# A change to a kernel

A Trainium2 kernel in raw Bass. Each change is traced through the code before it is run; then its result is given, and at the end why.

## The inputs

From the reference program:

~~~python
kernel_name = 'mk_seq_preln_d1_jaxref_r8_3b5cac'
_drawn_inputs = setup_inputs
def setup_inputs(seed: int=0):
    np.random.seed(seed)
    _w = jnp.asarray
    def _L0_attn_setup():
        import jax, jax.numpy as jnp
        import numpy as np
        B, T, C, H = (2, 256, 128, 16)
        D = C // H
        def _alibi_slopes(n_heads):
            return 2.0 ** (-(8.0 / n_heads) * jnp.arange(1, n_heads + 1, dtype=jnp.float32))
        key = jax.random.key(seed)
        k1, k2, k3 = jax.random.split(key, 3)
        return {'x': jax.random.normal(k1, (B, T, C), dtype=jnp.float32), 'w_attn': jax.random.normal(k2, (C, 3 * C), dtype=jnp.float32) * 0.02, 'b_attn': jnp.zeros((3 * C,), dtype=jnp.float32), 'w_proj': jax.random.normal(k3, (C, C), dtype=jnp.float32) * 0.02, 'b_proj': jnp.zeros((C,), dtype=jnp.float32)}
    _L0_attn_in = _L0_attn_setup()
    def _L0_ffn_setup():
        import jax, jax.numpy as jnp
        import numpy as np
        TEMPERATURE = 0.5
        CAPACITY_FACTOR = 1.25
        TOP_K = 1
        key = jax.random.key(seed)
        ks = jax.random.split(key, 5)
        B, S, D, H, E = (4, 256, 128, 256, 8)
        s = 0.02
        return {'x': jax.random.normal(ks[0], (B, S, D), jnp.float32), 'gate_w': jax.random.normal(ks[1], (E, D), jnp.float32) * s, 'gate_b': jnp.zeros((E,), jnp.float32), 'rms_w': jnp.ones((E,), jnp.float32), 'w1': jax.random.normal(ks[2], (E, D, H), jnp.float32) * s, 'b1': jnp.zeros((E, H), jnp.float32), 'w2': jax.random.normal(ks[3], (E, H, D), jnp.float32) * s, 'b2': jnp.zeros((E, D), jnp.float32)}
    _L0_ffn_in = _L0_ffn_setup()
    _d = {'L0_attn_x': _L0_attn_in['x'], 'L0_attn_w_attn': _L0_attn_in['w_attn'], 'L0_attn_b_attn': _L0_attn_in['b_attn'], 'L0_attn_w_proj': _L0_attn_in['w_proj'], 'L0_attn_b_proj': _L0_attn_in['b_proj'], 'L0_ffn_gate_w': _L0_ffn_in['gate_w'], 'L0_ffn_gate_b': _L0_ffn_in['gate_b'], 'L0_ffn_rms_w': _L0_ffn_in['rms_w'], 'L0_ffn_w1': _L0_ffn_in['w1'], 'L0_ffn_b1': _L0_ffn_in['b1'], 'L0_ffn_w2': _L0_ffn_in['w2'], 'L0_ffn_b2': _L0_ffn_in['b2']}
    _x0 = _d['L0_attn_x']
    _d['L0_attn_x'] = jax.random.normal(jax.random.fold_in(jax.random.key(seed), 1), (4, 512, 128), dtype=_x0.dtype)
    del _x0
    return _d
def setup_inputs(seed=0):
    import zlib
    import numpy as np
    out = dict(_drawn_inputs(seed))
    spreads = {'L0_attn_b_attn': (0.0, 0.392),
     'L0_attn_b_proj': (0.0, 0.1),
     'L0_ffn_gate_b': (0.0, 0.8),
     'L0_ffn_rms_w': (1.0, 0.6),
     'L0_ffn_b1': (0.0, 0.1),
     'L0_ffn_b2': (0.0, 0.1)}
    factors = {'L0_attn_w_attn': 4.022, 'L0_ffn_gate_w': 8.0}
    for name, (base, spread) in spreads.items():
        noise = np.random.default_rng([zlib.crc32(name.encode()), seed]).standard_normal(out[name].shape)
        drawn = base * np.exp(spread * noise) if base else spread * noise
        out[name] = jnp.asarray(drawn.astype(out[name].dtype))
    for name, factor in factors.items():
        out[name] = (out[name] * factor).astype(out[name].dtype)
    return out
~~~

## The kernel

This version passes the check below. Parts that the changes do not touch are left out, as marked.

~~~python
from contextlib import ExitStack
from concourse import mybir
ALU = mybir.AluOpType
ACT = mybir.ActivationFunctionType
AX = mybir.AxisListType
F32 = mybir.dt.float32
F32R = mybir.dt.float32r
BF16 = mybir.dt.bfloat16
I32 = mybir.dt.int32
P = 128
QUADS = 4
QR = P // QUADS
# ... lines 13 to 20 left out
V_BANKS, A_BANKS = 3, 3
# ... lines 22 to 24 left out
MAX_ROWS = MAX_D * ROW_D + CONST_TERM
C_IDENT, C_MASK, C_KEY, C_QUERY, C_QUAD, C_CORNER = 0, 128, 640, 1152, 1156, 1160
PLACES = 16
EARLY_PLAN = {
    "max": (-1, 0, 2, 3, 4, 5, 6, 8, 9, 9, 11), "take_max": (12,),
# ... lines 30 to 37 stand in the diff
    "exp": (4, 5, 6, 7, 8, 9, 10, 10, 13, 15), "pv": (12, 15), "pv_last": (0,),
}
STAGES = {
    "y_low": (2, 14, 0), "y_high": (0, 4, 1), "y_norm": (0, 5, 1), "attention": (0, 7, 1),
    "z_norm": (0, 13, 1), "z": (0, 15, 1), "logits": (2, 4, 1), "route": (3, 4, 1), "gates": (3, 15, 1),
# ... lines 43 to 49 stand in the diff
TILES = (5, 1, 5, 5)
LAST_TILES = (2, 2, 4)
FFN1_AT = (1, 1, 2, 2, 4)
FFN2_AT = (4, 7, 9, 11, 14)
FFN_TAIL_AT, LOGITS_TAIL_AT = 4, 8
# ... lines 55 to 62 stand in the diff
    D = C // H
    NT = w2.shape[1]
    E = (columns.shape[1] - NT - 2) // 2
    TB = T // P
    SETS = H // QUADS
# ... lines 68 to 70 left out
    UNITS = len(EXP_UNITS)
# ... lines 72 to 75 left out
    assert C == P and T == 512 and D == 8 and NT == 16
    MAX_UNITS = [(3, (0,)), (2, (0,)), (3, (1,)), (2, (1,)), (1, (0, 1)), (3, (2,)), (2, (2,)),
                 (3, (3,)), (2, (3,)), (1, (2, 3)), (0, (0, 1, 2, 3))]
    KEY_BLOCKS = [[0], [1, 3], [2]]
    KIND_AT = [0, 512, 1024]
    PCOLS = 1280
    with ExitStack() as ctx:
        def sb(name, shape, dt=F32):
            return ctx.enter_context(nc.sbuf_tensor(name, shape, dt))
        def bank(name):
            return ctx.enter_context(nc.psum_tensor(name, [P, 512], F32))
        def sem(name):
            return ctx.enter_context(nc.semaphore(name))
        cst = sb("cst", [P, C_QUAD + QUADS])
        ident = cst[:, C_IDENT:C_IDENT + P]
        zeros = sb("zeros", [P, T])
        ident_bf = sb("ident_bf", [P, P], BF16)
# ... lines 93 to 97 left out
        w1_hi = sb("w1_hi", [P, NT * P], F32R)
        w1_lo = sb("w1_lo", [P, NT * P], F32R)
        w2_sb = sb("w2_sb", [P, NT, C])
        cols_sb = sb("cols_sb", [P, 2 * E + NT + 2])
        gate_sb = cols_sb[:, 0:E]
        b2_cols = cols_sb[:, E:2 * E]
        b1_cols = cols_sb[:, 2 * E:2 * E + NT]
        bq = cols_sb[:, 2 * E + NT:2 * E + NT + 1]
        bk = cols_sb[:, 2 * E + NT + 1:2 * E + NT + 2]
        gate_parts = sb("gate_parts", [P, 2 * E], F32R)
        rows_sb = sb("rows_sb", [P, 2 * C + 2 * E])
        bv_rows = rows_sb[:, 0:C]
        b_proj_rows = rows_sb[:, C:2 * C]
# ... lines 111 to 116 stand in the diff
        rstd1 = sb("rstd1", [P, TB])
        xn = sb("xn", [P, TB, C])
        xT_hi = sb("xT_hi", [P, T], F32R)
        xT_lo = sb("xT_lo", [P, T], F32R)
        q_full = sb("q_full", [P, T])
        k_full = sb("k_full", [P, T])
        q_hi = sb("q_hi", [P, T], F32R)
        q_lo = sb("q_lo", [P, T], F32R)
        k_hi = sb("k_hi", [P, T], F32R)
        k_lo = sb("k_lo", [P, T], F32R)
        q_stack = [sb(f"q_stack{i}", [P, SETS, T], F32R) for i in range(2)]
        k_stack = sb("k_stack", [P, SETS, QUADS, T], F32R)
# ... lines 129 to 134 left out
        unused = sb("unused", [P, V_BANKS, T], BF16)
# ... lines 136 to 138 left out
        corner = probs[:, 1, 0, 0:T]
        y_raw = sb("y_raw", [P, 2, T])
        rden = sb("rden", [P, 2, TB * QUADS, 2])
        y_norm = sb("y_norm", [P, TB * C])
        yT = sb("yT", [P, T])
        x_res = sb("x_res", [P, TB, C])
        xb_res = sb("xb_res", [P, TB, C])
        x2 = [sb(f"x2_{i}", [P, TB, C]) for i in range(2)]
# ... lines 147 to 159 left out
        gate = [sb(f"gate{i}", [P, TB]) for i in range(2)]
        hidden = sb("hidden", [P, HB, T])
        w1_sb = hidden[:, 0:NT * P // T, :].rearrange("p n t -> p (n t)")
        x_next = hidden[:, NT * P // T, :].rearrange("p (n c) -> p n c", n=TB)
        ffn_T = sb("ffn_T", [P, T])
        result = sb("result", [P, TB, C])
        v_ring = [bank(f"v_ring{i}") for i in range(V_BANKS)]
        a_ring = [bank(f"a_ring{i}") for i in range(A_BANKS)]
        pv_bank = bank("pv_bank")
        ffn_bank = bank("ffn_bank")
# ... lines 170 to 177 left out
        rows_loaded = sem("rows_loaded")
# ... lines 179 to 183 left out
        first_q_loaded = sem("first_q_loaded")
# ... lines 185 to 187 left out
        stored = sem("stored")
        wa_split = sem("wa_split")
        w1_split = sem("w1_split")
        w2_split = sem("w2_split")
        hidden_split = sem("hidden_split")
        v_const = sem("v_const")
# ... lines 194 to 199 stand in the diff
        e_filled = sem("e_filled")
        e_freed = sem("e_freed")
        g_filled = sem("g_filled")
        g_freed = sem("g_freed")
        dve_step = sem("dve_step")
# ... lines 205 to 208 left out
        q_split = sem("q_split")
        k_split = sem("k_split")
# ... lines 211 to 231 left out
        ffn2_done = sem("ffn2_done")
        b2_ready = sem("b2_ready")
        ffn_evacuated = sem("ffn_evacuated")
        result_ready = sem("result_ready")
        x_view = x.rearrange("b (n p) c -> b p n c", p=P)
        out_view = out.rearrange("b (n p) c -> b p n c", p=P)
# ... lines 238 to 267 left out
        def send_q(queue, g, part, s, loaded):
            queue.dma_start(q_stack[0][g::ROW_Q, s, :].bitcast(F32), part[s::SETS, :].bitcast(F32)).then_inc(loaded, 16)
        def inverse_sqrt(engine, settle, y, src, scale, eps, v, t, fused=False):
# ... lines 271 to 284 left out
        def _(sp):
            def load_x(b):
                if b >= 1:
                    sp.wait_ge(xn_ready, b)
                sp.dma_start(x_in[:], x_view[b]).then_inc(x_loaded, 16)
            def load_x_next():
                sp.dma_start(x_next, x_view[1]).then_inc(x_next_loaded, 16)
            def load_residual(b):
                if b >= 1:
                    sp.wait_ge(xb_ready, b)
                sp.dma_start(x_res[:], x_view[b]).then_inc(xres_loaded, 16)
            def load_q(b):
                if b >= 2:
                    sp.wait_ge(e_filled, UNITS * SETS * (b - 1))
                    sp.dma_start(q_stack[b % 2][MAX_ROWS:MAX_ROWS + 2 * ROW_D - CONST_TERM:ROW_Q, :, :].bitcast(F32),
                                 zeros[0:2 * QUADS * SETS, :]).then_inc(q_loaded, 16)
                if b == 1:
                    sp.wait_ge(q_const, SETS * (b + 1))
                for g, part in ((0, 0), (1, 0), (2, 1)):
                    sp.wait_ge(q_split, 2 * b + part + 1)
                    sp.dma_start(q_stack[b % 2][g::ROW_Q, :, :].bitcast(F32),
                                 (q_hi, q_lo)[part][:].bitcast(F32)).then_inc(q_loaded, 16)
            def load_rest_of_q(sets):
                sp.wait_ge(q_split, 2)
                for s in sets:
                    for g, part in ((0, q_hi), (1, q_hi), (2, q_lo)):
                        send_q(sp, g, part, s, q_loaded)
            def load_k(b, half, quads=range(QUADS)):
                if b == 0:
                    sp.wait_ge(k_const, QUADS * (half + 1))
                else:
                    sp.wait_ge(e_filled, UNITS * (SETS * (b - 1) + 2 * half + 2))
                sp.wait_ge(k_split, 2 * b + 1)
                for q in quads:
                    for g in (0, 2):
                        send_k(sp, k_hi, half, g, q, k_loaded[half][q])
            def load_max(b, s):
                sp.wait_ge(m_ready, SETS * b + s + 1)
                send_max(sp, MAX_ROWS, m_hi, b, s)
                if (b, s) != (0, 0):
                    send_max(sp, MAX_ROWS + ROW_D, m_lo, b, s)
            def store(b):
                sp.wait_ge(result_ready, b + 1)
                sp.dma_start(out_view[b], result[:]).then_inc(stored, 16)
            load_x(0)
            sp.dma_start(cst[:, C_KEY:], consts[:, C_KEY:C_CORNER]).then_inc(cst_loaded, 16)
            sp.dma_start(w_attn_sb[:], w_attn).then_inc(wa_loaded, 16)
            sp.dma_start(corner, consts[:, C_CORNER:]).then_inc(corner_loaded, 16)
            sp.dma_start(cst[:, C_MASK:C_KEY], consts[:, C_MASK:C_KEY]).then_inc(mask_loaded, 16)
            sp.dma_start(cols_sb[:], columns).then_inc(rows_loaded, 16)
            sp.dma_start(rows_sb[:], rows.to_broadcast([P, rows.shape[1]])).then_inc(rows_loaded, 16)
            load_x_next()
            sp.dma_start(w1_sb[:], w1).then_inc(w1_loaded, 16)
            load_k(0, 0, [0])
            sp.wait_ge(q_const, SETS)
# ... lines 340 to 345 stand in the diff
            load_max(0, 0)
            for b in range(B):
                for s in range(SETS):
                    if s == 0 and b >= 1:
# ... lines 350 to 353 left out
                    if s == 1 and b >= 2:
                        store(b - 2)
# ... lines 356 to 359 left out
                        load_max(*next_set(b, s))
                    if b == 0 and s == 0:
                        load_rest_of_q((SETS - 1,))
                        load_residual(0)
# ... lines 364 to 371 stand in the diff
                pool.tensor_copy(hi, src).then_inc(done, 1)
                pool.wait_ge(done, step + 1)
                pool.tensor_tensor(lo, src, hi.bitcast(F32), ALU.subtract).then_inc(done, 1)
            def split_low(b, part):
                full, hi, lo, parts, loads, count = (
                    (k_full, k_hi, k_lo, k_split, k_low_loaded[0] + k_low_loaded[1], K_LOW_LOADS * b),
                    (q_full, q_hi, q_lo, q_split, [q_loaded], q_count(b)))[part]
                pool.wait_ge(parts, 2 * b + 1)
                if b >= 1:
                    for loaded in loads:
                        pool.wait_ge(loaded, count)
# ... lines 383 to 386 left out
            def load_k_low(b, half):
# ... lines 388 to 391 left out
                pool.wait_ge(k_split, 2 * b + 2)
# ... lines 393 to 395 left out
            def settle(ins):
                steps[0] += 1
                ins.then_inc(pool_step, 1)
                pool.wait_ge(pool_step, steps[0])
            def x_rstd(b):
                pool.wait_ge(x_stats_ready, b + 1)
                inverse_sqrt(pool, settle, rstd1[:], mv1[:, :, 1], 1.0, EPS_LN, var[:, 0, :], var[:, 1, :])
                pool.sem_inc(x_rstd_ready, 1)
            def z_rstd(b):
                pool.wait_ge(z_stats_ready, b + 1)
                inverse_sqrt(pool, settle, rstd2[:], mv2[:, :, 1], 1.0, EPS_LN, var[:, 0, :], var[:, 1, :])
                pool.sem_inc(z_rstd_ready, 1)
# ... lines 408 to 412 left out
            def norm_logits(b):
                pool.wait_ge(square_ready, b + 1)
                inverse_sqrt(pool, settle, inverse_rms[:], mean_square[:], 1.0 / E, EPS_F32, var[:, 0, :], var[:, 1, :])
                settle(pool.tensor_tensor(lg2[:], lg[:], inverse_rms[:].unsqueeze(2).to_broadcast([P, TB, E]), ALU.mult))
                pool.tensor_tensor(lg[:], lg2[:], rms_rows.unsqueeze(1).to_broadcast([P, TB, E]),
                                   ALU.mult).then_inc(logits_normed, 1)
            pool.memset(zeros[:], 0.0).then_inc(zeros_set, 1)
            pool.wait_ge(zeros_set, 1)
            pool.affine_select(out=ident, in_=zeros[:, 0:P], compare_op=ALU.not_equal, fill=1.0, base=0,
                               pattern=[[1, P]], channel_multiplier=-1).then_inc(ident_set, 1)
            pool.affine_select(out=ident_bf[:], in_=zeros[:, 0:P], compare_op=ALU.not_equal, fill=1.0, base=0,
# ... lines 424 to 429 stand in the diff
                set_ones(v_ones[0], e)
            load_k_low(0, 0)
            load_k_low(0, 1)
            settle(pool.memset(v_ones[1][:], 0.0))
            for e in range(2):
                set_ones(v_ones[1], e)
            def residual(b):
# ... lines 437 to 439 left out
                pool.tensor_tensor(xb_res[:], x_res[:], b_proj_rows.unsqueeze(1).to_broadcast([P, TB, C]),
                                   ALU.add).then_inc(xb_ready, 1)
            for b in range(B):
                for s in range(SETS):
                    if b == 0 and s == 0:
                        pool.wait_ge(w1_loaded, 16)
                        split(w1_sb[:], w1_hi[:], w1_lo[:], w1_split, 0)
                        pool.wait_ge(rows_loaded, 32)
# ... lines 448 to 469 left out
        def _(act):
# ... lines 471 to 474 left out
            def exp_unit(b, s, unit):
# ... lines 476 to 480 left out
                cols = 128 * sum(TB - j for j in KEY_BLOCKS[kind])
# ... lines 482 to 489 left out
            def gelu_tile(b, m):
                n = NT * b + m
                act.wait_ge(g_filled, n + 1)
                if b == 0 and m == 0:
                    act.wait_ge(rows_loaded, 32)
                    act.wait_ge(w1_split, 2)
                if n >= HB:
                    act.wait_ge(ffn2_done, n - HB + 1)
                act.activation(hidden[:, n % HB, :], a_bank()[:], ACT.Gelu,
                               bias=b1_cols[:, m:m + 1]).then_inc(g_freed, 1)
            def evacuate_ffn(b):
                act.wait_ge(ffn2_done, NT * (b + 1))
                if b == 0:
                    act.wait_ge(b2_ready, 1)
                else:
                    act.wait_ge(result_ready, b)
                act.activation(ffn_T[:], ffn_bank[:], ACT.Identity, bias=b2_sum[:, 0:1]).then_inc(ffn_evacuated, 1)
            def gate_exponentials(b):
                act.wait_ge(gate_in, b + 1)
                act.activation(lge[:], lg2[:], ACT.Exp, scale=2.0).then_inc(gate_exp, 1)
            def split_high(b, part):
                full, hi, ready, parts, loads, count = (
                    (k_full, k_hi, k_ready, k_split, k_loaded[0] + k_loaded[1], K_LOADS * b),
                    (q_full, q_hi, q_ready, q_split, [q_loaded], q_count(b)))[part]
                act.wait_ge(ready, b)
                if b >= 1:
# ... lines 516 to 521 stand in the diff
                                   bias=cst[:, C_QUERY + s:C_QUERY + s + 1]).then_inc(q_const, 1)
            def k_constants(half, quads):
                for q in quads:
                    act.activation(k_stack[:, 2 * half:2 * half + 2, q, :],
                                   cst[:, C_KEY:C_KEY + T].unsqueeze(1).to_broadcast([P, 2, T]),
                                   ACT.Copy, scale=cst[:, C_QUAD + q:C_QUAD + q + 1]).then_inc(k_const, 1)
            act.wait_ge(zeros_set, 1)
            act.activation(lge[:], zeros[:, 0:TB * E].rearrange("p (n e) -> p n e", n=TB), ACT.Exp)
            act.wait_ge(cst_loaded, 16)
            k_constants(0, (0, 1))
            act.wait_ge(wa_loaded, 16)
            act.activation(w_attn_hi[:], w_attn_sb[:], ACT.Copy).then_inc(wa_split, 1)
# ... lines 534 to 547 stand in the diff
            send_max(act, MAX_ROWS + ROW_D, m_lo, 0, 0)
            for b in range(B):
                for s in range(SETS):
                    if s == 1 and b >= 2:
                        evacuate_ffn(b - 2)
                    fb, tiles = chunk(b, s)
                    for i, m in enumerate(tiles):
# ... lines 555 to 557 left out
                    if s == 0 and b >= 1 and not tiles:
# ... lines 559 to 561 left out
                    for unit in range(UNITS):
                        exp_unit(b, s, unit)
                        for stage, of in due(SCALAR_STAGES, b, s, unit, B):
                            if stage == "gates":
                                gate_exponentials(of)
# ... lines 567 to 569 left out
                                split_high(of, 1)
            evacuate_pv(B - 1, 1)
            for m in range(sum(LAST_TILES), NT):
                gelu_tile(B - 2, m)
            for m in range(NT):
# ... lines 575 to 583 stand in the diff
            a_uses = []
            def v_bank():
                n = uses[0]
                uses[0] += 1
                if n >= V_BANKS:
                    pe.wait_ge(v_freed, n - V_BANKS + 1)
                return v_ring[n % V_BANKS]
            def a_bank(freed, count):
                n = len(a_uses)
                a_uses.append((freed, count))
# ... lines 594 to 596 left out
            def split_product(dst, lhs, rhs):
                pe.matmul(dst, lhs[0], rhs[0], start=True, stop=False)
                pe.matmul(dst, lhs[0], rhs[1], start=False, stop=False)
                return pe.matmul(dst, lhs[1], rhs[0], start=False, stop=True)
            def idle_products(count):
                for _ in range(count):
                    pe.matmul(ffn_bank[:], unused[:, 0, 0:P], unused[:, 0, :], start=True, stop=True)
            def transpose_x(b):
                pe.wait_ge(xn_ready, b + 1)
                if b == 0:
                    pe.wait_ge(ident_set, 1)
                dst = v_bank()
                for n in range(TB):
                    last = pe.transpose(dst[:, n * P:(n + 1) * P], xn[:, n, :], ident)
                last.then_inc(v_filled, 1)
            def project_qk(b, part):
                pe.wait_ge(xT_ready, b + 1)
                if b == 0:
                    pe.wait_ge(wa_split, 2)
                cols = slice(part * C, (part + 1) * C)
                dst = v_bank()
                split_product(dst[:], (w_attn_hi[:, cols], w_attn_lo[:, cols]),
                              (xT_hi[:], xT_lo[:])).then_inc(v_filled, 1)
            def project_v(b):
                cols = slice(2 * C, 3 * C)
                dst = v_bank()
                for n in range(TB):
                    tok = slice(n * P, (n + 1) * P)
                    last = split_product(dst[:, tok], (xT_hi[:, tok], xT_lo[:, tok]),
                                         (w_attn_hi[:, cols], w_attn_lo[:, cols]))
                last.then_inc(v_filled, 1)
            def max_unit(b, s, k):
                if k == 0 and b < 2 and s == 0:
                    pe.wait_ge(q_const, SETS * (b + 1))
                if k == 0 and b == 0 and s % 2 == 0:
                    pe.wait_ge(k_const, QUADS * (s // 2 + 1))
                if k == 0 and b == 0 and s == 0:
                    pe.wait_ge(first_q_loaded, Q_LOADS)
# ... lines 635 to 642 left out
                cols = P * (n + 1)
                dst = v_bank()[:, 0:len(quads) * cols].rearrange("p (q t) -> p q t", t=cols)
                pe.matmul(dst, q_stack[b % 2][:, s, n * P:(n + 1) * P],
                          k_stack[:, s, quads[0]:quads[-1] + 1, 0:cols], start=True, stop=True).then_inc(v_filled, 1)
            def transpose_max(b, s):
                n = SETS * b + s
                pe.wait_ge(max_ready, n + 1)
                dst = v_bank()
                pe.transpose(dst[0:TB * QUADS, 0:P], row_max[:, n % 2, :], ident).then_inc(v_filled, 1)
            def exp_unit(b, s, k):
                n = SETS * b + s
                kind, quads = EXP_UNITS[k]
                if n == 0 and kind == 1:
                    pe.wait_ge(mask_ready, 2)
                if k == 0:
                    pe.wait_ge(m_loaded, 32 * (n + 1))
                dst = a_bank(e_freed, UNITS * n + k + 1)
                at = 0
                diagonals = []
                for q in quads:
                    for j in KEY_BLOCKS[kind]:
                        last = pe.matmul(dst[:, at:at + P * (TB - j)], k_stack[:, s, q, j * P:(j + 1) * P],
# ... lines 665 to 668 left out
                if kind == 0:
                    last.then_inc(e_filled, 1)
                    return
                blocks = len(diagonals)
                step = diagonals[-1]
# ... lines 674 to 676 left out
            def pv(b, s, kind):
# ... lines 678 to 691 left out
                for j in KEY_BLOCKS[kind]:
                    cols = P * (TB - j)
                    for q in range(QUADS):
                        last = pe.matmul(pv_bank[QR * q:QR * (q + 1), j * P:T], v_ones[b % 2][:, j, s, q, :],
# ... lines 696 to 699 left out
                if kind == KINDS - 1:
                    last.then_inc(pv_done, 1)
            def transpose_y(b, half):
                pe.wait_ge(pv_evacuated, 2 * b + half + 1)
                dst = v_bank()
                for n in range(TB):
                    last = pe.transpose(dst[:, n * P:(n + 1) * P], y_raw[:, half, n * P:(n + 1) * P], ident)
                last.then_inc(v_filled, 1)
            def transpose_y_norm(b):
                pe.wait_ge(y_norm_ready, 2 * (b + 1))
                dst = v_bank()
                for n in range(TB):
                    last = pe.transpose(dst[:, n * P:(n + 1) * P], y_norm[:, n * P:(n + 1) * P], ident)
                last.then_inc(v_filled, 1)
            def project_y(b):
# ... lines 715 to 717 left out
                dst = v_bank()
                for n in range(TB):
                    last = pe.matmul(dst[:, n * P:(n + 1) * P], yT[:, n * P:(n + 1) * P], w_proj_sb[:],
                                     start=True, stop=True)
                last.then_inc(v_filled, 1)
            def transpose_z(b):
                pe.wait_ge(z_ready, b + 1)
                dst = v_bank()
                for n in range(TB):
                    last = pe.transpose(dst[:, n * P:(n + 1) * P], z[:, n, :], ident)
                last.then_inc(v_filled, 1)
            def logits(b):
# ... lines 730 to 732 left out
                dst = v_bank()
                for n in range(TB):
# ... lines 735 to 737 left out
                    last = pe.matmul(sums, zT_lo[:, tok], gate_parts[:], start=False, stop=True)
                last.then_inc(v_filled, 1)
            def ffn1(b, m):
# ... lines 741 to 743 left out
                dst = a_bank(g_freed, n + 1)
                cols = slice(m * P, (m + 1) * P)
                split_product(dst[:], (w1_hi[:, cols], w1_lo[:, cols]), (zT_hi[:], zT_lo[:])).then_inc(g_filled, 1)
            def ffn2(b, m):
# ... lines 748 to 751 left out
                if b >= 1 and m == 0:
                    pe.wait_ge(ffn_evacuated, b)
                pe.matmul(ffn_bank[:], w2_sb[:, m, :], hidden[:, n % HB, :], start=(m == 0),
                          stop=(m == NT - 1)).then_inc(ffn2_done, 1)
            def ffn2_tail(m):
# ... lines 757 to 760 left out
                if m == 0:
                    pe.wait_ge(w2_split, 2)
                    pe.wait_ge(ffn_evacuated, b)
                pe.wait_ge(hidden_split, m + 1)
                cols, i = slice(m * C, (m + 1) * C), m % SPLIT_RING
                pe.matmul(ffn_bank[:], w2_hi[:, cols], hidden_hi[:, i, :], start=(m == 0), stop=False)
                pe.matmul(ffn_bank[:], w2_hi[:, cols], hidden_lo[:, i, :], start=False, stop=False)
                pe.matmul(ffn_bank[:], w2_lo[:, cols], hidden_hi[:, i, :], start=False,
                          stop=False).then_inc(ffn2_done, 1)
            def transpose_ffn(b):
                pe.wait_ge(ffn_evacuated, b + 1)
                dst = v_bank()
                for n in range(TB):
                    last = pe.transpose(dst[:, n * P:(n + 1) * P], ffn_T[:, n * P:(n + 1) * P], ident)
                last.then_inc(v_filled, 1)
            def side(b, s, k):
                for stage, of in due(STAGES, b, s, k, B):
# ... lines 778 to 793 left out
                    if stage == "q":
                        project_qk(of, 0)
                    if stage == "k":
                        project_qk(of, 1)
                    if stage == "v":
                        project_v(of)
                fb, tiles = chunk(b, s)
                for m, at in zip(tiles, FFN1_AT):
                    if k == at:
                        ffn1(fb, m)
                for m, at in zip(tiles, FFN2_AT):
                    if k == at:
                        ffn2(fb, m)
            pe.wait_ge(warm_set, 1)
            idle_products(18)
            transpose_x(0)
            idle_products(3)
# ... lines 811 to 823 stand in the diff
                        max_unit(*unit)
            for b in range(B):
                for s in range(SETS):
                    n = SETS * b + s
                    for k in range(PLACES):
# ... lines 829 to 831 left out
                        if planned(b, s, k, "take_max") and next_set(b, s)[0] < B:
                            transpose_max(*next_set(b, s))
                        for unit in planned(b, s, k, "exp"):
                            exp_unit(b, s, unit)
                        for kind in planned(b, s, k, "pv"):
                            pv(b, s, kind)
                        if planned(b, s, k, "pv_last") and n >= 1:
                            pv((n - 1) // SETS, (n - 1) % SETS, KINDS - 1)
            pv(B - 1, SETS - 1, KINDS - 1)
            tiles = range(sum(LAST_TILES), NT)
            for i, m in enumerate(tiles):
# ... lines 843 to 851 left out
            ffn2(B - 2, NT - 2)
            transpose_z(B - 1)
            ffn2(B - 2, NT - 1)
            for m in range(NT + FFN2_LAG):
                if m < NT:
                    ffn1(B - 1, m)
                if m == FFN_TAIL_AT:
                    transpose_ffn(B - 2)
                if m >= FFN2_LAG:
# ... lines 861 to 867 stand in the diff
            steps = [0]
            def v_bank():
                uses[0] += 1
                dve.wait_ge(v_filled, uses[0])
                return v_ring[(uses[0] - 1) % V_BANKS]
            def settle(ins):
                steps[0] += 1
                ins.then_inc(dve_step, 1)
                dve.wait_ge(dve_step, steps[0])
            def split(src, hi, lo, freed, ready):
                settle(dve.tensor_copy(hi, src))
                settle(dve.tensor_tensor(lo, src, hi.bitcast(F32), ALU.subtract))
                dve.sem_inc(freed, 1)
                dve.sem_inc(ready, 1)
            def statistics(src, stats, mv, ready):
                for n in range(TB):
                    ins = dve.bn_stats(stats[:, n, :], src[:, n, :])
                settle(ins)
                for n in range(TB):
                    ins = dve.bn_aggr(mv[:, n, :], stats[:, n, :])
                ins.then_inc(ready, 1)
            def normalise(src, mv, rstd, dst, ready):
                for n in range(TB):
                    ins = dve.tensor_scalar(dst[:, n, :], src[:, n, :], mv[:, n, 0:1], rstd[:, n:n + 1],
                                            ALU.subtract, ALU.mult)
                ins.then_inc(ready, 1)
# ... lines 894 to 901 left out
            def root_x(b):
                dve.wait_ge(x_stats_ready, b + 1)
                inverse_sqrt(dve, settle, rstd1[:], mv1[:, :, 1], 1.0, EPS_LN, rt[:, 0, :], rt[:, 1, :], fused=True)
                dve.sem_inc(x_rstd_ready, 1)
            def root_z(b):
                dve.wait_ge(z_stats_ready, b + 1)
                inverse_sqrt(dve, settle, rstd2[:], mv2[:, :, 1], 1.0, EPS_LN, rt[:, 0, :], rt[:, 1, :], fused=True)
                dve.sem_inc(z_rstd_ready, 1)
            def normalise_x(b):
                dve.wait_ge(x_stats_ready, b + 1)
                dve.wait_ge(x_rstd_ready, b + 1)
                if b >= 1:
                    dve.wait_ge(xT_ready, b)
                normalise(x_next if b == 1 else x_in, mv1, rstd1, xn, xn_ready)
            def normalise_z(b):
                dve.wait_ge(z_stats_ready, b + 1)
                dve.wait_ge(z_rstd_ready, b + 1)
                normalise(x2[b % 2], mv2, rstd2, z, z_ready)
            def take_xT(b):
                bank_ = v_bank()
                split(bank_[:], xT_hi[:], xT_lo[:], v_freed, xT_ready)
            def take_q(b):
                bank_ = v_bank()
                dve.wait_ge(q_split, 2 * b)
                settle(dve.tensor_scalar(q_full[:], bank_[:], bq, float(D) ** -0.5, ALU.add, ALU.mult))
                dve.sem_inc(v_freed, 1)
                dve.sem_inc(q_ready, 1)
# ... lines 929 to 945 stand in the diff
                dve.tensor_tensor(w_attn_lo[:], w_attn_sb[:], w_attn_hi[:].bitcast(F32),
                                  ALU.subtract).then_inc(wa_split, 1)
            def take_k(b):
                bank_ = v_bank()
                dve.wait_ge(k_split, 2 * b)
                settle(dve.tensor_scalar(k_full[:], bank_[:], bk, None, ALU.add))
                dve.sem_inc(v_freed, 1)
                dve.sem_inc(k_ready, 1)
            def take_v(b):
                bank_ = v_bank()
                if b < 2:
                    dve.wait_ge(v_const, 2 * (b + 1))
                else:
                    dve.wait_ge(pv_done, SETS * (b - 1))
                for s in range(SETS):
                    at = 8 * (s % 2)
                    src = bank_[:].rearrange("p (n q s i) -> p n q s i", n=TB, q=QUADS, s=SETS)[:, :, :, s, :]
                    bias = bv_rows.rearrange("p (a q s i) -> p a q s i", a=1, q=QUADS, s=SETS)[:, :, :, s, :]
                    ins = dve.tensor_tensor(v_ones[b % 2][:, :, s, :, at:at + D], src,
                                            bias.to_broadcast([P, TB, QUADS, D]), ALU.add)
                settle(ins)
                dve.sem_inc(v_freed, 1)
                dve.sem_inc(v_ready, 1)
            def max_unit(b, s, k):
                n = SETS * b + s
                t, quads = MAX_UNITS[k]
                bank_ = v_bank()
                cols = P * (t + 1)
                for i, q in enumerate(quads):
                    at = i * cols
                    ins = dve.tensor_tensor_reduce(unused[:, (uses[0] - 1) % V_BANKS, at:at + cols],
# ... lines 977 to 980 left out
                ins.then_inc(v_freed, 1)
                if k == len(MAX_UNITS) - 1:
                    dve.wait_ge(v_freed, uses[0])
                    dve.sem_inc(max_ready, 1)
            def take_max(b, s):
                n = SETS * b + s
                bank_ = v_bank()
# ... lines 988 to 993 left out
                dve.sem_inc(v_freed, 1)
                dve.sem_inc(m_ready, 1)
            def take_y(b, half):
                bank_ = v_bank()
                rows = bank_[:].rearrange("p (g r) -> p g r", r=QR)
                settle(dve.reciprocal(rden[:, half, :, :], rows[:, :, 16::8]))
                dst = y_norm[:].rearrange("p (g h e i) -> p g h e i", h=2, e=2, i=D)[:, :, half, :, :]
                settle(dve.tensor_tensor(dst, rows[:, :, 0:16].rearrange("p g (e i) -> p g e i", e=2),
                                         rden[:, half, :, :].unsqueeze(3).to_broadcast([P, TB * QUADS, 2, D]), ALU.mult))
                dve.sem_inc(v_freed, 1)
                dve.sem_inc(y_norm_ready, 1)
            def take_yT(b):
                bank_ = v_bank()
                settle(dve.tensor_copy(yT[:], bank_[:]))
                dve.sem_inc(v_freed, 1)
                dve.sem_inc(yT_ready, 1)
            def take_attention(b):
                bank_ = v_bank()
                dve.wait_ge(xb_ready, b + 1)
                settle(dve.tensor_tensor(x2[b % 2][:], bank_[:].rearrange("p (n c) -> p n c", n=TB), xb_res[:], ALU.add))
                dve.sem_inc(v_freed, 1)
                dve.sem_inc(x2_ready, 1)
                statistics(x2[b % 2], stats2, mv2, z_stats_ready)
            def take_zT(b):
                bank_ = v_bank()
                if b >= 1:
                    dve.wait_ge(g_filled, NT * b)
                split(bank_[:], zT_hi[:], zT_lo[:], v_freed, zT_ready)
            def take_logits(b):
                bank_ = v_bank()
# ... lines 1024 to 1027 left out
                dve.sem_inc(v_freed, 1)
                settle(dve.tensor_tensor(lg2[:], lg[:], lg[:], ALU.mult))
                dve.tensor_reduce(mean_square[:], lg2[:], AX.X, ALU.add).then_inc(square_ready, 1)
# ... lines 1031 to 1042 left out
            def take_ffn(b):
                bank_ = v_bank()
                if b >= 1:
                    dve.wait_ge(stored, 16 * b)
                for n in range(TB):
                    ins = dve.scalar_tensor_tensor(out=result[:, n, :], in0=bank_[:, n * P:(n + 1) * P],
                                                   scalar=gate[b % 2][:, n:n + 1], in1=x2[b % 2][:, n, :],
                                                   op0=ALU.mult, op1=ALU.add)
                settle(ins)
                dve.sem_inc(v_freed, 1)
                dve.sem_inc(result_ready, 1)
            def split_hidden(m):
# ... lines 1055 to 1058 left out
                if m >= SPLIT_RING:
                    dve.wait_ge(ffn2_done, n - SPLIT_RING + 1)
# ... lines 1061 to 1063 left out
            def side(b, s, k):
                for stage, of in due(STAGES, b, s, k, B):
# ... lines 1066 to 1083 left out
                    if stage == "ffn":
                        take_ffn(of)
                    if stage == "b2" and of == 0:
                        dve.tensor_reduce(b2_sum[:], b2_cols, AX.X, ALU.add).then_inc(b2_ready, 1)
                    if stage == "x_stats":
                        take_x(of)
                    if stage == "x_norm":
                        normalise_x(of)
                    if stage == "x":
                        take_xT(of)
                    if stage == "q":
                        take_q(of)
                    if stage == "k":
                        take_k(of)
                    if stage == "v":
                        take_v(of)
# ... lines 1100 to 1102 left out
            normalise_x(0)
            low_weights()
            take_xT(0)
            take_x(1)
# ... lines 1107 to 1121 stand in the diff
                        max_unit(*unit)
            for b in range(B):
                for s in range(SETS):
                    for k in range(PLACES):
# ... lines 1126 to 1128 left out
                        if planned(b, s, k, "take_max") and next_set(b, s)[0] < B:
                            take_max(*next_set(b, s))
# ... lines 1131 to 1136 left out
            for m in range(SPLIT_TILES):
                split_hidden(m)
                if m == FFN_TAIL_AT - 1:
                    take_ffn(B - 2)
                if m == LOGITS_TAIL_AT - 1:
# ... lines 1142 to 1148 stand in the diff
    c = np.zeros((P, C_CORNER + T), np.float32)
    c[:, C_IDENT:C_IDENT + P] = np.eye(P)
    c[:, C_MASK + T - P:C_MASK + T] = np.where(np.arange(P)[None, :] > np.arange(P)[:, None], MASKED, 0.0)
    slopes = (2.0 ** (-(8.0 / H) * np.arange(1, H + 1))).astype(np.float32)
    high = (slopes.view(np.uint32) & np.uint32(0xFFFFF000)).view(np.float32)
    for q in range(QUADS):
        heads = slice(QUADS * q, QUADS * q + SETS)
        alibi = [ROW_D * d + ROW_Q * q + CONST_TERM for d in range(ALIBI_D, MAX_D)]
        maxima = [ROW_D * d + ROW_Q * q + CONST_TERM for d in range(MAX_D, 8)]
        c[alibi, C_KEY:C_KEY + T] = np.arange(T)
        c[maxima, C_KEY:C_KEY + T] = 1.0
# ... lines 1160 to 1172 left out
def kernel(**inputs):
# ... lines 1174 to 1178 left out
    E, C, F = w1.shape
# ... lines 1180 to 1200 left out
~~~

## The check

Each version is built for the chip and then run in the instruction-level simulator with its race detector on. The run must end, and the outputs must be finite and agree with the reference within bounds. A version can fail by a data race, a semaphore race, a deadlock, NaN or inf, wrong values, a read of memory that it has not written, or a refusal by the build. The simulator fills memory that was never written with NaN and refuses most reads of bytes that still belong to an earlier tile.

## Change 1, to the kernel above

~~~diff
--- before.py
+++ after.py
@@ -30,8 +30,8 @@
     "exp": (4, 4, 5, 6, 8, 8, 9, 11, 12, 14), "pv": (11, 15), "pv_last": (0,),
 }
 FIRST_PLAN = {
-    "max": (-1, -1, -1, -1, -1, -1, 0, 1, 2, 3, 4), "take_max": (6,),
-    "exp": (0, 1, 2, 3, 4, 5, 6, 7, 9, 10), "pv": (9, 12), "pv_last": (0,),
+    "max": (-1, -1, -1, -1, 0, 1, 2, 3, 4, 5, 6), "take_max": (8,),
+    "exp": (0, 0, 1, 2, 3, 4, 5, 6, 7, 9), "pv": (9, 12), "pv_last": (0,),
 }
 LATER_PLAN = {
     "max": (-1, -1, 2, 3, 4, 5, 6, 7, 9, 10, 11), "take_max": (13,),
@@ -43,7 +43,7 @@
     "ffn": (1, 14, 2), "x_stats": (0, 15, -1), "x_norm": (1, 7, -1), "x": (1, 10, -1), "k": (1, 12, -1),
     "q": (1, 15, -1), "v": (1, 14, -1), "b2": (2, 15, 0),
 }
-AHEAD = ("x_stats", "x_norm", "x", "k", "q", "v")
+AHEAD = {"x_norm": (0, 9), "x": (0, 13), "k": (1, 2), "v": (1, 6), "q": (1, 9)}
 SCALAR_STAGES = {
     "k_high": (1, 7, -1), "q_high": (1, 9, -1), "gates": (3, 6, 1),
 }
@@ -55,8 +55,8 @@
 SPLIT_TILES, SPLIT_RING, FFN2_LAG = 14, 4, 3
 def due(stages, b, s, k, batches):
     return [(name, b - behind) for name, (step, place, behind) in stages.items()
-            if (s, k) == (step, place) and 0 <= b - behind < batches
-            and not (name in AHEAD and b - behind == 1)]
+            if 0 <= b - behind < batches and not (name == "x_stats" and b - behind == 1)
+            and (s, k) == (AHEAD.get(name, (step, place)) if b - behind == 1 else (step, place))]
 def block_kernel(nc, x, w_attn, w_proj, w1, w2, columns, rows, consts, out):
     B, T, C = x.shape
     H = 16
@@ -111,6 +111,7 @@
         gate_b_rows = rows_sb[:, 2 * C:2 * C + E]
         rms_rows = rows_sb[:, 2 * C + E:2 * C + 2 * E]
         b2_sum = sb("b2_sum", [P, 1])
+        bq_scaled = sb("bq_scaled", [P, 1])
         x_in = sb("x_in", [P, TB, C])
         stats1 = sb("stats1", [P, TB, 6])
         mv1 = sb("mv1", [P, TB, 2])
@@ -194,6 +195,7 @@
         zeros_set = sem("zeros_set")
         mask_ready = sem("mask_ready")
         q_const = sem("q_const")
+        bias_scaled = sem("bias_scaled")
         k_const = sem("k_const")
         v_filled = sem("v_filled")
         v_freed = sem("v_freed")
@@ -340,6 +342,8 @@
             sp.wait_ge(q_split, 1)
             send_q(sp, 0, q_hi, 0, first_q_loaded)
             send_q(sp, 1, q_hi, 0, first_q_loaded)
+            sp.wait_ge(q_split, 2)
+            send_q(sp, 2, q_lo, 0, first_q_loaded)
             load_k(0, 0, [3])
             load_rest_of_q((1, 2))
             load_k(0, 1)
@@ -364,8 +368,11 @@
                         sp.dma_start(w_proj_sb[:], w_proj).then_inc(wp_loaded, 16)
                         sp.dma_start(w2_sb[:], w2).then_inc(w2_loaded, 16)
             store(B - 2)
-            store(B - 1)
-            sp.wait_ge(stored, 16 * B)
+            for h in range(2):
+                tiles = slice(h * TB // 2, (h + 1) * TB // 2)
+                sp.wait_ge(result_ready, B + h)
+                sp.dma_start(out_view[B - 1][:, tiles, :], result[:, tiles, :]).then_inc(stored, 16)
+            sp.wait_ge(stored, 16 * (B + 1))
         @block.gpsimd
         def _(pool):
             def split(src, hi, lo, done, step):
@@ -424,6 +431,8 @@
                                pattern=[[1, P]], channel_multiplier=-1).then_inc(mask_ready, 1)
             pool.affine_select(out=score_mask[:], in_=zeros[:, 0:P], compare_op=ALU.is_ge, fill=MASKED_SCORE, base=0,
                                pattern=[[1, P]], channel_multiplier=-1).then_inc(mask_ready, 1)
+            pool.wait_ge(rows_loaded, 32)
+            pool.tensor_scalar(bq_scaled[:], bq, float(D) ** -0.5, None, ALU.mult).then_inc(bias_scaled, 1)
             pool.wait_ge(xT_ready, 1)
             settle(pool.memset(v_ones[0][:], 0.0))
             for e in range(2):
@@ -516,6 +525,14 @@
                     for loaded in loads:
                         act.wait_ge(loaded, count)
                 act.activation(hi[:], full[:], ACT.Copy).then_inc(parts, 1)
+            def first_high_parts():
+                act.wait_ge(rows_loaded, 32)
+                act.wait_ge(v_filled, 2)
+                act.activation(k_hi[:], v_ring[1][:], ACT.Identity, bias=bk).then_inc(k_split, 1)
+                act.wait_ge(bias_scaled, 1)
+                act.wait_ge(v_filled, 3)
+                act.activation(q_hi[:], v_ring[2][:], ACT.Identity, bias=bq_scaled[:, 0:1],
+                               scale=float(D) ** -0.5).then_inc(q_split, 1)
             def q_constants(i):
                 for s in range(SETS):
                     act.activation(q_stack[i][:, s, :], corner, ACT.Identity,
@@ -534,14 +551,12 @@
             k_constants(0, (2, 3))
             act.wait_ge(corner_loaded, 16)
             q_constants(0)
+            first_high_parts()
             act.wait_ge(k_const, QUADS)
             act.wait_ge(k_split, 1)
             for q in (1, 2):
                 for g in (0, 2):
                     send_k(act, k_hi, 0, g, q, k_loaded[0][q])
-            act.wait_ge(q_const, SETS)
-            act.wait_ge(q_split, 2)
-            send_q(act, 2, q_lo, 0, first_q_loaded)
             k_constants(1, range(QUADS))
             q_constants(1)
             act.wait_ge(m_ready, 1)
@@ -575,9 +590,13 @@
                 gelu_tile(B - 1, m)
                 if m == 1:
                     evacuate_ffn(B - 2)
-                if m == NT - 3:
-                    gate_exponentials(B - 1)
-            evacuate_ffn(B - 1)
+            gate_exponentials(B - 1)
+            act.wait_ge(ffn2_done, NT * B)
+            act.wait_ge(result_ready, B - 1)
+            for h in range(2):
+                cols = slice(h * T // 2, (h + 1) * T // 2)
+                act.activation(ffn_T[:, cols], ffn_bank[:, cols], ACT.Identity,
+                               bias=b2_sum[:, 0:1]).then_inc(ffn_evacuated, 1)
         @block.tensor
         def _(pe):
             uses = [0]
@@ -811,13 +830,11 @@
             project_qk(0, 1)
             project_qk(0, 0)
             project_v(0)
-            transpose_x(1)
+            idle_products(16)
             for k in range(len(MAX_UNITS)):
                 max_unit(0, 0, k)
+                idle_products(1)
             transpose_max(0, 0)
-            project_qk(1, 1)
-            project_qk(1, 0)
-            project_v(1)
             for k in range(PLACES):
                 for unit in maxima_due(-1, k):
                     if unit[1] == 1:
@@ -861,7 +878,12 @@
                     ffn2_tail(m - FFN2_LAG)
                 if m == LOGITS_TAIL_AT:
                     logits(B - 1)
-            transpose_ffn(B - 1)
+            for h in range(2):
+                pe.wait_ge(ffn_evacuated, B + h)
+                dst = v_bank()
+                for n in range(h * TB // 2, (h + 1) * TB // 2):
+                    last = pe.transpose(dst[:, n * P:(n + 1) * P], ffn_T[:, n * P:(n + 1) * P], ident)
+                last.then_inc(v_filled, 1)
         @block.vector
         def _(dve):
             uses = [0]
@@ -929,17 +951,15 @@
             def first_parts():
                 dve.wait_ge(rows_loaded, 32)
                 bank_ = v_bank()
-                settle(dve.tensor_scalar(k_hi[:], bank_[:], bk, None, ALU.add))
-                dve.sem_inc(k_split, 1)
+                dve.wait_ge(k_split, 1)
                 settle(dve.scalar_tensor_tensor(out=k_lo[:], in0=bank_[:], scalar=bk, in1=k_hi[:].bitcast(F32),
                                                 op0=ALU.add, op1=ALU.subtract))
                 dve.sem_inc(k_split, 1)
                 dve.sem_inc(v_freed, 1)
                 bank_ = v_bank()
                 settle(dve.tensor_scalar(q_full[:], bank_[:], bq, float(D) ** -0.5, ALU.add, ALU.mult))
+                dve.wait_ge(q_split, 1)
                 dve.sem_inc(v_freed, 1)
-                dve.tensor_copy(q_hi[:], q_full[:]).then_inc(q_split, 1)
-                dve.wait_ge(q_split, 1)
                 dve.tensor_tensor(q_lo[:], q_full[:], q_hi[:].bitcast(F32), ALU.subtract).then_inc(q_split, 1)
             def low_weights():
                 dve.wait_ge(wa_split, 1)
@@ -1107,15 +1127,10 @@
             first_parts()
             take_v(0)
             root_x(1)
-            normalise_x(1)
-            take_xT(1)
             dve.wait_ge(mask_loaded, 16)
             for k in range(len(MAX_UNITS)):
                 max_unit(0, 0, k)
             take_max(0, 0)
-            take_k(1)
-            take_q(1)
-            take_v(1)
             for k in range(PLACES):
                 for unit in maxima_due(-1, k):
                     if unit[1] == 1:
@@ -1142,7 +1157,14 @@
                     take_logits(B - 1)
             route(B - 1)
             take_gates(B - 1)
-            take_ffn(B - 1)
+            dve.wait_ge(stored, 16 * (B - 1))
+            for h in range(2):
+                bank_ = v_bank()
+                for n in range(h * TB // 2, (h + 1) * TB // 2):
+                    ins = dve.scalar_tensor_tensor(out=result[:, n, :], in0=bank_[:, n * P:(n + 1) * P],
+                                                   scalar=gate[(B - 1) % 2][:, n:n + 1], in1=x2[(B - 1) % 2][:, n, :],
+                                                   op0=ALU.mult, op1=ALU.add)
+                ins.then_inc(result_ready, 1)
 def constants(H, T):
     import numpy as np
     SETS = H // QUADS
~~~

### Trace

1. The hunks in order.
- `FIRST_PLAN`: moves places of max units, `take_max` and exp units in set (0, 0).
- `AHEAD`: a tuple becomes a dict of (step, place) for batch 1. `due` uses it, so x_norm/x/k/v/q of batch 1 move into batch 0's loop.
- `bq_scaled` [P, 1] in SBUF and semaphore `bias_scaled`.
- SP sends the q_lo part of set 0 after `q_split` 2.
- The last store becomes two halves; the final wait is `16 * (B + 1)`.
- Pool writes `bq_scaled`.
- ACT gains `first_high_parts`, which reads `v_ring[1]`, `v_ring[2]` and writes `k_hi`, `q_hi`. ACT loses its q_lo send.
- ACT's last evacuation of `ffn_bank` is halved.
- PE prologue: batch 1 work is removed; `idle_products(16)` and an `idle_products(1)` after each `max_unit` are added. The last transpose is halved.
- DVE `first_parts` waits for ACT's hi parts. Batch 1 prologue work is removed, and the last `take_ffn` is halved.

2. `due` and the batch 1 order. For b=0 and behind −1, `b - behind` is 1: x_norm falls at (0,9), x at (0,13), k at (1,2), v at (1,6), q at (1,9). `x_stats` of 1 stays excluded, and `take_x(1)` and `root_x(1)` stand in the DVE prologue. `normalise_x(1)` waits `x_rstd_ready` 2 and `xT_ready` 1, both given by then. `transpose_x(1)` waits `xn_ready` 2, and the projections follow in the order k, v, q, so `project_v` has its xT wait behind `project_qk(1, 1)`. Other batch 1 names fall through `AHEAD.get` to their own places.

3. Could ACT's `split_high` now wait too early? `k_high` is due at (1,7) and `q_high` at (1,9) on ACT, places counted by exp unit, unchanged. They wait `k_ready`/`q_ready` 1, which `take_k(1)` and `take_q(1)` raise at (1,2) and (1,9). Those stand in set 1 of batch 0 on PE and DVE too. The PE loop calls whose exact order is left out (lines 829 to 831) cannot be checked further. `x_next` is hidden tile 4. FFN stages belong to later batches, so a read at (0,9) seems well before the first gelu.

4. `first_high_parts`, semaphores. PE's v uses are: transpose_x(0) ring 0, fill 1; k ring 1, fill 2; q ring 2, fill 3; v ring 0, fill 4. ACT waits 2 for `v_ring[1]` and 3 for `v_ring[2]`, which match. ACT raises `k_split` to 1; DVE waits 1 and raises it to 2. `q_split` goes the same way. Bank 1 is freed after k_lo, and bank 2 after `dve.wait_ge(q_split, 1)`, so PE cannot overwrite a bank ACT still reads. `bias_scaled` comes from Pool after `rows_loaded` 32, with both DMAs queued early on SP. No cycle shows: SP waits `q_split` 2, which needs ACT and DVE, and neither has an unmet wait on SP's later sends there. `q_const` SETS is waited on by SP before its q sends, so ACT's lost wait is covered.

5. `first_high_parts`, values. ACT computes scale·x + bq·scale, while DVE computes (x + bq)·scale into `q_full`. q_lo is q_full − q_hi, so the pair still sums to q_full. `bq_scaled` has its writer on Pool before its only reader.

6. Bank 2 has two readers. DVE's `tensor_scalar(q_full[:], bank_[:], ...)` stands before `dve.wait_ge(q_split, 1)`, and ACT reads `v_ring[2]` after the same fill. Nothing orders the two reads. The Trainium skill's PSUM page says two engines on one bank and quadrant collide at once, ScalarE reads against VectorE reads included. For k, `dve.wait_ge(k_split, 1)` comes before the bank read, so only q is exposed. Whether the detector counts read with read is not printed, so this is a possible conflict of the chip's banks.

7. The new idle products. The function is `pe.matmul(ffn_bank[:], unused[:, 0, 0:P], unused[:, 0, :], start=True, stop=True)`. It reads SBUF `unused`, slot 0, all 512 columns. Who writes `unused`? DVE's `max_unit` does: `dve.tensor_tensor_reduce(unused[:, (uses[0] - 1) % V_BANKS, at:at + cols], ...`. Can that be slot 0 while an idle product reads?

8. DVE's uses by hand, with V_BANKS = 3. take_xT is use 1, k use 2, q use 3, take_v use 4. `max_unit` k=0 is use 5, slot 4 % 3 = 1. k=1 is use 6, slot 2. k=2 is use 7, slot 6 % 3 = 0. `MAX_UNITS[2]` is `(3, (1,))`, so cols = 512 and the write covers all of `unused[:, 0, :]`. k=5 and k=8 also land on slot 0.

9. PE's order around it. `max_unit(0, 0, 2)` ends with `.then_inc(v_filled, 1)`, which makes 7. The next instruction is `idle_products(1)`, which has no wait and reads slot 0. DVE's wait is `v_filled` 7, met by the matmul before the idle one. So DVE's write of slot 0 and PE's read of slot 0 both start after the same event, and nothing orders them.

10. Does a later wait close it? The max unit k=3 is PE use 8 (n = 7) and waits `v_freed` 5; k=4 waits 6; k=5 waits 7, the free that DVE gives after k=2. The idle products after k=2, k=3 and k=4 are therefore all before any order with the write of k=2. The left-out lines 635 to 642 stand inside `max_unit`, before its matmul; a wait there cannot sit between the k=2 matmul and the idle product after it. In the other direction, DVE waits only on `v_filled`, which idle products never raise; DVE's k=2 write follows fill 7, and the idle product behind that fill is uncovered.

11. Were the earlier idle products safe? The 18 and 3 of the prologue, and the new 16 after `project_v(0)`, come before the k=2 matmul in PE order. The Trainium skill's TensorE page says matmuls complete in program order, so fill 7 covers them. Only the products between max units are bare. Their output in `ffn_bank` is thrown away by the first `start=(m == 0)` matmul, so values would not show it, but the access itself is unordered.

12. The tail. `result_ready` reaches B − 1 from full batches, then B and B + 1; SP waits B and B + 1. `stored` gains B − 1 stores and two halves, which makes 16·(B + 1). `ffn_evacuated` B and B + 1 match PE's waits. The halves take separate `v_bank` slots, so PE writing half 1 does not meet DVE reading half 0. ACT's wait on `result_ready` B − 1 covers `ffn_T`'s earlier readers. All counts agree.

13. Weighing. The certain fault is PE's read of `unused[:, 0, :]` by the idle product after max unit 2 against DVE's write of the same bytes in that unit. The double read of bank 2 by ACT and DVE comes earlier in time and falls in the same class if counted. No deadlock or value fault showed. The forecast is that the race detector reports a data race.

Verdict before the run: it fails with a data race (chance of passing: 5 in 100).

### Result

The version failed with a data race.

~~~text
PsumBankConflict: PSUM bank conflict (core 0): DVE READ(v_ring2) and the earlier Activation READ(v_ring2) both use PSUM bank 2, partitions 0-31, and nothing orders them: the earlier instruction is Activation instruction #12 and engine DVE is only synchronized with Activation instructions through #11.
Prior Instruction I-716 : ACT Activation wait:S[v_filled]>=3 out=[dt.float32r@q_hi_set:[[512, 128], [1, 512]]] in=[dt.float32@v_ring2_set:[[512, 128], [1, 512]], dt.float32@bq_scaled_set:[[1, 128], [1, 1]], 0.3535533905932738, 0] func=ActivationFunctionType.Identity  update:S[q_split]++1
Current Instruction I-3514 : DVE TensorScalarPtr wait:S[v_filled]>=3 out=[dt.float32@q_full_set:[[512, 128], [1, 512]]] in=[dt.float32@v_ring2_set:[[512, 128], [1, 512]], dt.float32@cols_sb_set+32:[[34, 128], [1, 1]], 0.3535533905932738] op0=AluOpType.add reverse0=False op1=AluOpType.mult reverse1=False apply_transpose=False is_tensor_scalar_addr=False is_scalar_tensor_tensor=False is_tensor_tensor_scan=False negate_second_output=False  update:S[dve_step]++1
~~~

## Trying a fix

Step 6 found the reported fault: in v_ring2, I-3514, the DVE read into q_full, is unordered after I-716, Activation #12 writing q_hi; DVE knows Activation only through #11. Its wait must come first. Steps 7 to 10 found the idle products' race on unused; they need operands that stay unwritten there.

~~~diff
--- before.py
+++ after.py
@@ -834,5 +834,5 @@
             for k in range(len(MAX_UNITS)):
                 max_unit(0, 0, k)
-                idle_products(1)
+                pe.matmul(ffn_bank[:], w_attn_hi[:, 0:P], xT_hi[:], start=True, stop=True)
             transpose_max(0, 0)
             for k in range(PLACES):
@@ -958,6 +958,6 @@
                 dve.sem_inc(v_freed, 1)
                 bank_ = v_bank()
+                dve.wait_ge(q_split, 1)
                 settle(dve.tensor_scalar(q_full[:], bank_[:], bq, float(D) ** -0.5, ALU.add, ALU.mult))
-                dve.wait_ge(q_split, 1)
                 dve.sem_inc(v_freed, 1)
                 dve.tensor_tensor(q_lo[:], q_full[:], q_hi[:].bitcast(F32), ALU.subtract).then_inc(q_split, 1)
~~~

The moved wait puts ACT's read of bank 2 before both DVE accesses, as for k, and ACT's q path needs nothing later from DVE. The idle product now reads w_attn_hi and xT_hi, which project_qk already waited for; xT_hi is rewritten only after transpose_x(1), later in PE order. No count changes. The main risk is a fault in left-out lines around the moved batch 1 stages, hidden until now, so passing is likely but not certain. Chance of passing: 77 in 100.

The patched version passed the check.

The pass confirms that the patched version meets the check, which is all it confirms, as it was not run on a chip. The patch cures the fault and gives up the overlap of the two reads of bank 2. The forecast's "before both DVE accesses" is false: DVE reads that bank once there, since `q_lo` is made from `q_full`. The idle product's swap was not tested alone; by the code it removes the race on `unused`.

## Why change 1 failed

The Trainium skill's PSUM page gives the rule: ScalarE and VectorE may not be in one bank and quadrant at once, reads against reads included. It measures such a pair on a chip as raising an error, with mostly wrong data. Whether the two reads overlap in time on a chip was not run. Before the change DVE alone read that bank, and `q_hi` was copied from `q_full`.

The trace in hindsight. The forecast of a data race was right, but its leading cause was not the one reported. Step 6 found the reported pair exactly, and the result settles its doubt: the detector does count a read against a read.

Step 13 is wrong to call only the idle product's read "the certain fault" and to leave bank 2 "if counted"; the pair in bank 2 is the one that the run met.

Steps 7 to 10 recount correctly: DVE's use 7 writes slot 0, and PE first waits `v_freed` 7 at k=5. No run reported that race. The patched version lacks it, because the product between max units reads `w_attn_hi` and `xT_hi`. Step 3 partly rested on left-out lines.

To carry over. When a change gives a second engine a read of a PSUM bank and quadrant that another engine reads, check that one read is ordered after the other's completion, since two reads there at the same time collide as well. A wait placed after the read protects only what follows it.
